# A change to a kernel

A Trainium2 kernel in raw Bass. Each change is traced through the code before it is run; then its result is given, and at the end why.

## The inputs

From the reference program:

~~~python
kernel_name = 'mk_gnn_preln_d4_gnn_r16_704b61'
~~~

The reference program's inputs, by name, type and shape:

~~~text
x: float32 [512, 512]
src: int32 [16384]
dst: int32 [16384]
edge_type_2: int32 [16384]
edge_weight: float32 [16384]
node_vec1: float32 [512, 1]
L0_gnn_W_gcn: float32 [2, 512, 512]
L0_gnn_b_gcn: float32 [2, 512]
L0_gnn_W_mlp: float32 [2, 512, 512]
L0_gnn_b_mlp: float32 [2, 512]
L1_gnn_f_w1: float32 [64, 16]
L1_gnn_f_b1: float32 [16]
L1_gnn_f_w2: float32 [16, 16]
L1_gnn_f_b2: float32 [16]
L1_gnn_s1_w: float32 [4, 16, 512]
L1_gnn_s1_b: float32 [4, 512]
L1_gnn_b1_w: float32 [4, 16, 512]
L1_gnn_b1_b: float32 [4, 512]
L1_gnn_wq: float32 [4, 512, 512]
L1_gnn_bq: float32 [4, 512]
L1_gnn_wk: float32 [4, 512, 512]
L1_gnn_bk: float32 [4, 512]
L1_gnn_wv: float32 [4, 512, 512]
L1_gnn_bv: float32 [4, 512]
L1_gnn_wo: float32 [4, 512, 512]
L1_gnn_bo: float32 [4, 512]
L1_gnn_s2_w: float32 [4, 16, 512]
L1_gnn_s2_b: float32 [4, 512]
L1_gnn_b2_w: float32 [4, 16, 512]
L1_gnn_b2_b: float32 [4, 512]
L1_gnn_m_w1: float32 [4, 512, 512]
L1_gnn_m_b1: float32 [4, 512]
L1_gnn_m_w2: float32 [4, 512, 512]
L1_gnn_m_b2: float32 [4, 512]
L2_gnn_W: float32 [512, 512]
L2_gnn_b: float32 [512]
L2_gnn_diffusion_weights: float32 [4]
L3_gnn_basis1: float32 [30, 512, 512]
L3_gnn_att1: float32 [2, 30]
L3_gnn_gate_w1: float32 [2, 512, 1]
L3_gnn_root1: float32 [512, 512]
L3_gnn_bias1: float32 [512]
L3_gnn_basis2: float32 [30, 512, 512]
L3_gnn_att2: float32 [2, 30]
L3_gnn_gate_w2: float32 [2, 512, 1]
L3_gnn_root2: float32 [512, 512]
L3_gnn_bias2: float32 [512]
~~~

## The kernel

This version passes the check below. Parts that the changes do not touch are left out, as marked.

~~~python
from contextlib import ExitStack
import concourse.bass as bass
from concourse import mybir
ALU = mybir.AluOpType
ACT = mybir.ActivationFunctionType
AX = mybir.AxisListType
F32 = mybir.dt.float32
F32R = mybir.dt.float32r
I32 = mybir.dt.int32
I16 = mybir.dt.int16
U8 = mybir.dt.uint8
P = 128
NODES = 512
D = 512
NT = NODES // P
# ... lines 16 to 21 left out
SLOTS = 4
HEADS = 4
DH = D // HEADS
BLOCKS = 4
FREQS = 32
PERIOD = 16
# ... lines 28 to 34 stand in the diff
UNITS = SHIFTS // PAIR
SET_ROWS = QUADS * SHIFTS
SETS0 = (D - 2 * P) // SET_ROWS
SETS1 = (D - P) // SET_ROWS
SETS = SETS0 + SETS1
EARLY_SETS = 5
STEPS = 3
# ... lines 42 to 47 left out
class Tiles:
    def __init__(self, names, base, banks=None):
        self.at = {n: j for j, n in enumerate(names)}
        self.base, self.n, self.banks = base, len(names), banks
        self.end = base + len(names)
    def bank(self, name):
        return self.banks[name] if self.banks else self.at[name] % RING
def l1_order():
# ... lines 56 to 62 left out
        o += PT(h - 1) + ([("v", 3)] if h == 1 else []) + scores(h) + [("PV", h - 1)]
        if h + 1 < HEADS:
            o += [("q", h + 1), ("k", h + 1)]
    o += PT(HEADS - 1) + [("PV", HEADS - 1)]
    o += [("o", 0), ("o", 1)] + ln("b", 0) + ln("b", 1) + [("o", 2), ("Tb", 0), ("Tb", 1)] + ln("b", 2)
# ... lines 68 to 74 stand in the diff
            return ctx.enter_context(nc.sbuf_tensor(name, shape, dt))
        def sem(name):
            return top.enter_context(nc.semaphore(name))
        pre = Tiles(["tab", "flag", "z1", "z2"], 0, {"tab": 0, "flag": 1, "z1": 0, "z2": 0})
        mid = Tiles(["deg", "dinv"], pre.end)
        n0 = Tiles([(s, l, t) for l in range(2) for s in ("G", "U", "H") for t in range(4)], mid.end)
        cnt = Tiles([("C", j) for j in range(NT)], n0.end)
        order1 = l1_order()
        n1 = Tiles(order1, cnt.end)
        assert n1.n % RING == 0
        PER = n1.n
        n2 = Tiles([("T", t) for t in range(4)] + [("A", k, t) for k in range(STEPS + 1) for t in range(4)],
                   n1.base + BLOCKS * PER)
        n3 = Tiles([("T", t) for t in range(4)]
                   + [n for l in range(2) for n in [("g", l)] + [("Z", l, r, t) for r in range(2) for t in range(4)]
                      + [("R", l, t) for t in range(4)]], n2.end)
# ... lines 91 to 93 left out
        HI1 = e
        names1 = [n for n in order1 if n[0] in ("Ta", "v", "q", "k", "PT", "PV", "Tb", "M")]
        hi1 = {n: j for j, n in enumerate(names1)}
        PERH = len(names1)
        hi2, e = highs([n for n in n2.at if n[0] == "T" or n[1] < STEPS], HI1 + BLOCKS * PERH)
# ... lines 99 to 105 stand in the diff
        stk = sb("stk", [P, NODES], F32R)
        bias_rows = sb("bias_rows", [P, D], F32R)
        rowno = sb("rowno", [P, 1], I32)
        minus_odd = sb("minus_odd", [P, 1])
        minus_low = sb("minus_low", [P, 1])
# ... lines 111 to 122 left out
        dw = sb("dw", [P, STEPS + 1])
        rdw = sb("rdw", [P, STEPS, NT])
        gw = sb("gw", [P, 2, KT, 2])
        gwh = sb("gwh", [P, 2, KT, 2], F32R)
        gwl = sb("gwl", [P, 2, KT, 2], F32R)
        ge = sb("ge", [P, 2 * NT])
# ... lines 129 to 140 stand in the diff
        cg = ExitStack()
        craw = sb("craw", [P, 2, D], ctx=cg)
# ... lines 143 to 148 stand in the diff
        CT = [sb(f"CT{r}", [P, NT, NODES], I16, ctx=ec) for r in range(2)]
        ec2 = ExitStack()
        eint = sb("eint", [P, 3, P], I32, ctx=ec2)
        ewt = sb("ewt", [P, P], ctx=ec2)
        efl = sb("efl", [P, 3, P], ctx=ec2)
# ... lines 154 to 181 left out
        ec2.close()
# ... lines 183 to 191 left out
        bas = sb("bas", [P, BSLOTS, D], ctx=ec)
        macc = sb("macc", [P, 2, D], ctx=ec)
        ec.close()
        c1 = ExitStack()
        xl = sb("xl", [P, NT, D], ctx=c1)
# ... lines 197 to 205 left out
        PT_l = sb("PT_l", [P, NT, NODES], F32R, ctx=c1)
        oT_h = sb("oT_h", [P, HEADS, NODES], F32R, ctx=c1)
        oT_l = sb("oT_l", [P, HEADS, NODES], F32R, ctx=c1)
        c1.close()
        cc = ExitStack()
# ... lines 211 to 222 stand in the diff
        acc2 = sb("acc2", [P, NT, D], ctx=c2)
        c2.close()
        c3 = ExitStack()
        Z_h = sb("Z_h", [P, 2, NT, D], F32R, ctx=c3)
        Z_l = sb("Z_l", [P, 2, NT, D], F32R, ctx=c3)
# ... lines 228 to 231 left out
        c3y = ExitStack()
        y3 = sb("y3", [P, NT, D], ctx=c3y)
        c3y.close()
# ... lines 235 to 237 left out
        c3.close()
# ... lines 239 to 249 left out
        tile_taken = sem("tile_taken")
# ... lines 251 to 254 left out
        dst_ready = sem("dst_ready")
        onehot_ready = sem("onehot_ready")
        scaled_ready = sem("scaled_ready")
        onehot_used = sem("onehot_used")
        pass_ready = sem("pass_ready")
# ... lines 260 to 268 stand in the diff
        set_taken = sem("set_taken")
        set_stored = sem("set_stored")
        emb_step = sem("emb_step")
        emb_act = sem("emb_act")
        deg_step = sem("deg_step")
        deg_act = sem("deg_act")
        deg_pool = sem("deg_pool")
        cnt_step = sem("cnt_step")
# ... lines 277 to 301 left out
        l2_step = sem("l2_step")
# ... lines 303 to 311 left out
        W2 = W1 + 6 * BLOCKS
# ... lines 313 to 324 left out
        def block_weight(i, j):
            return l1[("wv", "wq", "wk", "wo", "m_w1", "m_w2")[j]][bass.ds(i, 1)].rearrange("a (t p) n -> p (a t) n", p=P)
        def weight_source(w):
            if w < W1:
                return rows(l0[("W_gcn", "W_mlp")[w % 2]][w // 2])
            if w < W2:
                return block_weight(*divmod(w - W1, 6))
            if w == W2:
                return rows(l2["W"])
            l, j = divmod(w - W3, 3)
            return rows(mix_d[l, j]) if j < 2 else rows(l3["root"][l])
# ... lines 336 to 338 left out
        def _(sp):
            for t, d in enumerate((src_d, dst_d, type_d)):
                sp.dma_start(eint[:, t, :], d.rearrange("(t p) -> t p", p=P)).then_inc(edges_loaded, 16)
            sp.dma_start(ewt[:], w_d.rearrange("(t p) -> t p", p=P)).then_inc(edges_loaded, 16)
            sp.dma_start(x[:], rows(x_d)).then_inc(x_loaded, 16)
            sp.wait_ge(const_ready, 1)
            n_small = [0]
            def small(dst, src):
                sp.dma_start(dst, src, allow_slow_non_contiguous=True).then_inc(small_loaded, 16)
                n_small[0] += 1
            for l in range(2):
                small(att[:, l, :], l3["att"][l].rearrange("(a r) b -> a (r b)", a=1).broadcast_to([P, 2 * BASES]))
                for i in range(QUADS):
                    c = SHIFTS - 1 + i * SHIFTS
                    small(att_shift[i * BASES:(i + 1) * BASES, l, c:c + SET_ROWS + 1:SET_ROWS], l3["att"][l].rearrange("r b -> b r"))
            for l in range(2):
                for r in range(2):
                    small(gw[:, l, :, r], l3["gate_w"][l][r, :, 0].rearrange("(k p) -> p k", p=P))
            vecs = [l0["b_gcn"][0:1], l0["b_mlp"][0:1], l0["b_gcn"][1:2], l0["b_mlp"][1:2]]
            vecs += [b.rearrange("(a d) -> a d", a=1) for b in (l2["b"], l3["bias"][0], l3["bias"][1])]
            for j, v in enumerate(vecs):
                small(bias_raw[2 * j:2 * j + 2, :], v.broadcast_to([2, D]))
            small(noise[:], noise_d.rearrange("n a -> a n").broadcast_to([2 * FREQS, NODES]))
            small(fw1[:], l1["f_w1"])
            small(fb1[:], l1["f_b1"].rearrange("(c a) -> c a", a=1))
            for g in range(3):
                small(fw2[:, 32 * g:32 * g + COND], l1["f_w2"])
                small(cb[32 * g:32 * g + COND, :], l1["f_b2"].rearrange("(c a) -> c a", a=1))
            small(dw[:], l2["dw"].rearrange("(a d) -> a d", a=1).broadcast_to([P, STEPS + 1]))
            assert n_small[0] == SMALL
            def load_cond(b, n, ready):
                if ready is not None:
                    sp.wait_ge(cond_ready, ready)
                for k in range(2):
                    w_, b_ = l1[("s", "b")[k] + f"{n + 1}_w"], l1[("s", "b")[k] + f"{n + 1}_b"]
                    for g in range(3):
                        sp.dma_start(craw[32 * g:32 * g + COND, k, :],
                                     w_[bass.ds(b, 1)].rearrange("a c d -> (a c) d")).then_inc(cond_loaded, 16)
                    sp.dma_start(craw[96:98, k, :], b_[bass.ds(b, 1)].broadcast_to([2, D])).then_inc(cond_loaded, 16)
            sp.wait_ge(cond_clear, 1)
# ... lines 379 to 385 left out
            def load_unit(t, q, s):
                if not (isinstance(q, int) and isinstance(t, int) and t == q == 0):
                    sp.wait_ge(quad_used, t * UNITS + (q * 2 + (s - 1)))
                first, apart = first_row(t)
                for i in range(QUADS):
                    src = l3["basis"][layer(t)][:, bass.ds(first + (q * (2 * PAIR) + (s * PAIR + i * apart)), PAIR), :]
                    sp.dma_start(quad[i * BASES:(i + 1) * BASES, s, :, :], src).then_inc(quad_loaded[s], 16)
            def load_pair(t, q):
                for s in range(2):
                    load_unit(t, q, s)
            def store_set(t):
                sp.wait_ge(set_taken, t + 1)
                for r in range(2):
                    for i in range(QUADS):
                        part, (first, apart) = (r * QUADS + i) * SHIFTS, first_row(t)
                        sp.dma_start(mix_d[layer(t), r, bass.ds(first + i * apart, SHIFTS), :], mixed[part:part + SHIFTS, :]
                                     ).then_inc(set_stored, 16)
            def bases(c, g):
                l, k = PIECES[c]
# ... lines 405 to 415 stand in the diff
            def next_groups(count):
                for c, g in groups[:count]:
                    bases(c, g)
                    if g == GROUPS - 1:
                        store_mix(c)
                del groups[:count]
            pairs = [(t, q) for t in range(1, EARLY_SETS) for q in range(UNITS // 2)]
            def next_pair():
                load_pair(*pairs.pop(0))
            load_pair(0, 0)
            load_pair(0, 1)
            next_groups(1)
            load_pair(0, 2)
            load_pair(0, 3)
# ... lines 430 to 439 left out
            sp.wait_ge(pass_act, 2 * NT)
            sp.wait_ge(pass_dve, NT)
            for r in range(2):
                sp.dma_start(ct_d[r], CT[r][:]).then_inc(ct_stored, 16)
            store_set(1)
            for count in GROUPS_MID:
                next_groups(count)
                next_pair()
            for k, count in enumerate(GROUPS_0):
                next_groups(count)
                if k == 2:
                    store_set(2)
                next_pair()
            def load_biases(i):
# ... lines 454 to 459 stand in the diff
                load_pair(t, 1)
# ... lines 461 to 475 stand in the diff
            store_set(3)
            while pairs:
                next_groups(1)
# ... lines 479 to 498 stand in the diff
            sp.wait_ge(out_stored, 16 * NT)
        @block.gpsimd
        def _(pool):
            g = nc.gpsimd
            for clear in (att_shift, bias_raw, fw2, cb, craw, braw, ones, half, zero_l, minus_low, minus_loww, ident, quarter):
# ... lines 504 to 562 left out
            with pool.Fori(0, BLOCKS - 1) as i:
                block_lows(i, False)
            block_lows(BLOCKS - 1, True)
# ... lines 566 to 574 left out
        def _(act):
# ... lines 576 to 583 left out
                    act.wait_ge(tile_ready, freed)
                a.activation(wh[s][:], wraw[r][:], ACT.Copy).then_inc(weight_hi, 1)
            def hw(w):
                late = (W3, W3 + 3)
                high_weight(w, slot(w), w % 2, w // 2, last_use(w - 3) + 1 if w >= 3 else None,
# ... lines 589 to 595 stand in the diff
            def take_set(t):
                if not (isinstance(t, int) and t == 0):
                    act.wait_ge(set_stored, t * (16 * 2 * QUADS))
                act.wait_ge(quad_used, t * UNITS + UNITS)
                a.activation(mixed[:], mix_ps[:], ACT.Copy).then_inc(set_taken, 1)
            def bank(T, name):
                return ring[:, T.bank(name), :]
            def high(T, base, name, out, func=ACT.Copy, **kw):
                act.wait_ge(tile_ready, base + (T.at[name] + 1))
                src = bank(T, name)
                if len(out.shape) == 3:
                    src = src.rearrange("p (a b) -> p a b", a=out.shape[1])
                a.activation(out, src, func, **kw).then_inc(hi_ready, 1)
# ... lines 609 to 614 left out
            def turn(m, q, bits):
                with act.If(((bits >> q) & 1) > 0):
                    for u in range(BODY):
                        n = q * BODY + (m * ET + u)
                        act.wait_ge(dst_ready, n + 1)
                        s, e = u % SLOTS, bass.ds(q * BODY + u, 1)
# ... lines 621 to 626 left out
            for m in range(NT):
                bits = act.value_load(turn_bits[0:1, m:m + 1], min_val=0, max_val=2 ** TURNS - 1)
                with act.Fori(0, TURNS // SPAN) as g:
                    with act.If(((bits >> (g * SPAN)) & (2 ** SPAN - 1)) > 0):
                        with act.Fori(0, SPAN) as q:
# ... lines 632 to 667 left out
                    a.activation(slope[:, t % 2, :], bank(n0, ("H", l, t)), ACT.Copy, scale=0.01).then_inc(slope_ready, 1)
                    if l == 0:
                        act.wait_ge(leaky_ready, t + 1)
                        a.activation(hb_h[1][:, t, :], hv[:, t % 2, :], ACT.Copy).then_inc(hi_ready, 1)
            for j in range(NT):
# ... lines 673 to 679 stand in the diff
                    high(n1, b, name, out, func)
                def hwi(j, freed):
                    if last:
                        hw(W1 + 6 * i + j)
                    else:
# ... lines 685 to 751 left out
            with act.Fori(0, BLOCKS - 1) as i:
                block_highs(i, False)
            block_highs(BLOCKS - 1, True)
# ... lines 755 to 759 left out
            for k in range(1, STEPS):
# ... lines 761 to 764 left out
            take_set(SETS - 1)
# ... lines 766 to 788 left out
        def _(dve):
# ... lines 790 to 798 left out
            def low(T, base, name, hi_count, out, hi, func=None, scalar=None):
                dve.wait_ge(hi_ready, hi_count + 1)
                src = bank(T, name)
                if len(out.shape) == 3:
                    src = src.rearrange("p (a b) -> p a b", a=out.shape[1])
                if func is None:
                    v.tensor_tensor(out, src, f(hi), ALU.subtract).then_inc(tile_taken, 1)
                else:
                    v.scalar_tensor_tensor(out, src, scalar, f(hi), func, ALU.subtract).then_inc(tile_taken, 1)
# ... lines 808 to 811 left out
            def norm_stats(src, t, n):
                v.bn_stats(stats[:, t, :], src).then_inc(ln_stats, 1)
# ... lines 814 to 817 left out
                v.tensor_scalar(ve[:, t:t + 1], mv[:, t, 1:2], EPS, None, ALU.add).then_inc(ln_var, 1)
            def normalise(out, src, t, n):
                dve.wait_ge(ln_rstd, n + 1)
                v.tensor_scalar(out, src, mv[:, t, 0:1], rstd[:, t:t + 1], ALU.subtract, ALU.mult).then_inc(ln_xn, 1)
# ... lines 822 to 830 left out
            v.scalar_tensor_tensor(turn_of[:, 2, :], turn_of[:, 0, :], BODY - 1.0, turn_of[:, 1, :], ALU.is_le, ALU.mult
# ... lines 832 to 835 left out
            v.tensor_tensor(turn_hit[:], tile_hit[:].unsqueeze(2).broadcast_to([P, NT, TURNS]),
                            turn_of[:, 2, :].unsqueeze(1).broadcast_to([P, NT, TURNS]), ALU.mult).then_inc(table_ready, 1)
# ... lines 838 to 844 left out
            v.scalar_tensor_tensor(turn_hit[:].rearrange("p m q -> p (m q)"), bank(pre, "flag")[:, 0:NT * TURNS], 1.0,
                                   pow2[:].rearrange("p m q -> p (m q)"), ALU.min, ALU.mult).then_inc(tile_taken, 1)
# ... lines 847 to 850 left out
            def selectors_and_angles():
                v.tensor_scalar(selv[:, 1, :, :], selv[:, 0, :, :], 0.0, None, ALU.is_ge).then_inc(sel_step, 1)
                dve.wait_ge(sel_step, 1)
                v.scalar_tensor_tensor(sel[:].rearrange("p a b -> p (a b)"), selv[:, 0, :, :].rearrange("p a b -> p (a b)"), 1.0,
                                       selv[:, 1, :, :].rearrange("p a b -> p (a b)"), ALU.is_le, ALU.mult).then_inc(sel_step, 1)
                v.tensor_scalar(rowno[:], rowno[:], 1, None, ALU.bitwise_and).then_inc(sel_step, 1)
                dve.wait_ge(sel_step, 3)
                v.tensor_scalar(minus_odd[:], rowno[:], -1.0, None, ALU.mult).then_inc(sel_step, 1)
# ... lines 859 to 862 left out
                v.scalar_tensor_tensor(bias_rows[:], f(bias_rows[:]), minus_odd[:], bias_raw[:], ALU.mult, ALU.add).then_inc(sel_step, 1)
                v.tensor_tensor(gwl[:], gw[:], f(gwh[:]), ALU.subtract).then_inc(sel_step, 1)
                v.tensor_scalar(noise[:], noise[:], freq[:], 1.0 / PERIOD, ALU.mult, ALU.mult).then_inc(emb_step, 1)
                dve.wait_ge(emb_step, 1)
                v.tensor_scalar(noise[:], noise[:], quarter[:], None, ALU.add).then_inc(emb_step, 1)
                dve.wait_ge(emb_step, 2)
                v.tensor_scalar(rnd[:], noise[:], MAGIC, MAGIC, ALU.add, ALU.subtract).then_inc(emb_step, 1)
                dve.wait_ge(emb_step, 3)
                v.tensor_tensor(noise[:], noise[:], rnd[:], ALU.subtract).then_inc(emb_step, 1)
            def silu_argument():
                ready(pre, pre.base, "z1")
                v.tensor_scalar(sil[1][:], bank(pre, "z1")[0:COND, :], fb1[:], None, ALU.add).then_inc(tile_taken, 1)
            def silu():
                dve.wait_ge(emb_act, 2)
                v.tensor_scalar(sil[0][:], sil[0][:], 1.0, None, ALU.add).then_inc(emb_step, 1)
# ... lines 878 to 880 left out
                v.tensor_tensor(sil[0][:], sil[0][:], sil[1][:], ALU.mult).then_inc(emb_step, 1)
            def stack_conditioning():
                xn_c = selv[:, 0, 0:NT, :].rearrange("p a b -> p (a b)")
                ready(pre, pre.base, "z2")
                v.tensor_scalar(xn_c, bank(pre, "z2"), cb[:], None, ALU.add).then_inc(tile_taken, 1)
# ... lines 886 to 888 left out
                v.scalar_tensor_tensor(stk[:], f(stk[:]), minus_low[:], xn_c, ALU.mult, ALU.add).then_inc(emb_step, 1)
            def split_cond(n, count):
                dve.wait_ge(cond_loaded, count * 128 + 128)
                v.tensor_copy(cond[:, 2 * n:2 * n + 2, :], craw[:]).then_inc(cond_hi, 1)
                dve.wait_ge(cond_hi, count + 1)
                v.scalar_tensor_tensor(cond[:, 2 * n:2 * n + 2, :], f(cond[:, 2 * n:2 * n + 2, :]), minus_loww[:], craw[:],
                                       ALU.mult, ALU.add).then_inc(cond_ready, 1)
            v.engine_nop().then_inc(basis_used, BSLOTS)
            def mix_at(c, g, s):
# ... lines 898 to 913 stand in the diff
                for c, g, s in matrices[:count]:
                    mix_at(c, g, s)
                del matrices[:count]
            def turn(m, q, bits):
                with dve.If(((bits >> q) & 1) > 0):
                    for u in range(BODY):
                        n = q * BODY + (m * ET + u)
                        s, e = u % SLOTS, bass.ds(q * BODY + u, 1)
# ... lines 922 to 924 left out
                        for r in range(scaled_by_act(u), 4):
                            v.tensor_scalar(ohd[:, s, r, :], cols, dstT[:, e], scales[r][:, e], ALU.is_equal, ALU.mult)
# ... lines 927 to 932 left out
            def some_turns(m, g, bits):
                with dve.If(((bits >> (g * SPAN)) & (2 ** SPAN - 1)) > 0):
                    with dve.Fori(0, SPAN) as q:
# ... lines 936 to 940 left out
            for m in range(NT):
                bits = dve.value_load(turn_bits[0:1, m:m + 1], min_val=0, max_val=2 ** TURNS - 1)
                with dve.Fori(0, TURNS // SPAN) as g:
# ... lines 944 to 948 left out
                mix(BSLOTS)
# ... lines 950 to 958 left out
            mix(MIX_MID[0])
# ... lines 960 to 967 left out
            mix(MIX_MID[1])
            dve.wait_ge(deg_pool, 1)
            v.scalar_tensor_tensor(dg[:, 3, :], dg[:, 0, :], 0.0, dg[:, 2, :], ALU.is_gt, ALU.mult).then_inc(deg_step, 1)
            dve.wait_ge(deg_step, 2)
            for j in range(NT):
                v.tensor_scalar(diag[:, j, :], ident[:], dg[:, 3, j:j + 1], None, ALU.mult).then_inc(deg_step, 1)
            mix(MIX_MID[2])
# ... lines 975 to 978 left out
            for m in range(NT):
                v.scalar_tensor_tensor(Araw[:, m, :], Araw[:, m, :], dg[:, 3, m:m + 1], D2[:], ALU.mult, ALU.mult).then_inc(deg_step, 1)
# ... lines 981 to 983 left out
            for l in range(2):
                gb, ub = 1 - l, l
                for m in range(KT):
                    low(n0, n0.base, ("G", l, m), hi0[("G", l, m)], hb_l[gb][:, m, :], hb_h[gb][:, m, :])
                    mix(MIX_G[m])
                for m in range(KT):
                    low(n0, n0.base, ("U", l, m), hi0[("U", l, m)], hb_l[ub][:, m, :], hb_h[ub][:, m, :])
                    mix(MIX_G[m])
                for t in range(NT):
# ... lines 993 to 998 left out
                    else:
                        v.tensor_tensor(x[:, t, :], x[:, t, :], hv[:, t % 2, :], ALU.add).then_inc(tile_taken, 1)
                    mix(MIX_H[t])
            step = [0]
            def counted(ins):
                step[0] += 1
                ins.then_inc(cnt_step, 1)
                return step[0]
            for j in range(NT):
                ready(cnt, cnt.base, ("C", j))
                if j:
                    dve.wait_ge(cnt_step, CNT * j)
                C = bank(cnt, ("C", j))
                counted(v.tensor_scalar(ctmp[0][:], C, 0.0, NOEDGE, ALU.is_equal, ALU.mult))
                counted(v.tensor_scalar(ctmp[1][:], C, 1.0, None, ALU.max))
                top_c = counted(v.reduce_max(rowsum[:, 1, j:j + 1], C, AX.X))
                v.tensor_tensor(ctmp[2][:], C, Csum[:, j, :], ALU.add).then_inc(tile_taken, 1)
                dve.wait_ge(cnt_step, top_c)
# ... lines 1017 to 1019 left out
                dve.wait_ge(cnt_step, one)
                d = ctmp[2][:, j * P:(j + 1) * P]
                loop = counted(v.tensor_tensor(d, d, ident[:], ALU.add))
                dve.wait_ge(cnt_step, loop)
                total = counted(v.reduce_sum(rowsum[:, 0, j:j + 1], ctmp[2][:], AX.X))
                counted(v.tensor_copy(adj[:, j, :], ctmp[2][:]))
                dve.wait_ge(cnt_step, total)
                counted(v.reciprocal(rinv[:, j:j + 1], rowsum[:, 0, j:j + 1]))
                mix(MIX_CNT[j])
# ... lines 1029 to 1035 stand in the diff
            for t in range(NT):
                norm_stats(x[:, t, :], t, NT + t)
            for t in range(NT):
                normalise(xl[:, t, :], x[:, t, :], t, NT + t)
                dve.wait_ge(ln_xn, NT + t + 1)
                v.tensor_scalar(xl[:, t, :], xl[:, t, :], 0.0, None, ALU.max).then_inc(xl_ready, 1)
# ... lines 1042 to 1045 left out
            with dve.Fori(0, BLOCKS) as i:
# ... lines 1047 to 1053 left out
                def conditioned(s, t):
# ... lines 1055 to 1057 left out
                    v.scalar_tensor_tensor(yp[:, t, :], xl[:, t, :], mv[:, t, 0:1], bank(n1, ("S" + s, t)), ALU.subtract,
                                           ALU.mult).then_inc(tile_taken, 1)
# ... lines 1060 to 1062 left out
                    v.scalar_tensor_tensor(yp[:, t, :], yp[:, t, :], rstd[:, t:t + 1], bank(n1, ("B" + s, t)), ALU.mult,
                                           ALU.add).then_inc(tile_taken, 1)
# ... lines 1065 to 1069 left out
                def residual(name, t):
                    ready(n1, b, (name, t))
                    v.tensor_tensor(xl[:, t, :], xl[:, t, :], bank(n1, (name, t)), ALU.add).then_inc(tile_taken, 1)
                def masked(h):
                    if h == 1:
                        dve.wait_ge(x_stored, 16)
                    for j in range(NT):
                        ready(n1, b, ("s", h, j))
                        hold()
                        v.tensor_tensor_reduce(out=probs_of[h % 2][:, j, :], in0=bank(n1, ("s", h, j)), in1=mask[:, j, :],
                                               scale=-SCALE, scalar=3e38, op0=ALU.add, op1=ALU.min,
                                               accum_out=nmin[:, h % 2, j:j + 1]).then_inc(tile_taken, 1)
                def inverse_sums(h):
# ... lines 1083 to 1086 left out
                    v.tensor_tensor(rden[:, h % 2, :], rden[:, h % 2, :], hasedge[:], ALU.mult).then_inc(rden_ready, 1)
                def query(h):
                    lo(("q", h), qk_l[:, 0, :], qk_h[:, 0, :])
                def key(h):
                    lo(("k", h), qk_l[:, 1, :], qk_h[:, 1, :])
                def probs_T(h):
                    for m in range(NT):
# ... lines 1094 to 1099 stand in the diff
                dve.wait_ge(braw_loaded, i * 96 + 96)
                v.tensor_copy(brow[:], braw[:]).then_inc(brow_hi, 1)
                dve.wait_ge(brow_hi, i + 1)
                v.scalar_tensor_tensor(brow[:], f(brow[:]), minus_odd[:], braw[:], ALU.mult, ALU.add).then_inc(brow_ready, 1)
                conditioned("a", 2)
                transposed("a", 1)
                value(0)
                conditioned("a", 3)
# ... lines 1108 to 1116 stand in the diff
                query(1)
                key(1)
                for h in range(1, HEADS):
# ... lines 1120 to 1128 stand in the diff
                probs_T(HEADS - 1)
                mean_value(HEADS - 1)
                nb = i * 8 + 12
                for t in range(2):
                    residual("o", t)
# ... lines 1134 to 1140 left out
                        transposed("b", 0)
                        transposed("b", 1)
                    conditioned("b", t)
                for t in range(2, NT):
                    transposed("b", t)
# ... lines 1146 to 1154 stand in the diff
                v.tensor_tensor(x[:, t, :], x[:, t, :], xl[:, t, :], ALU.add).then_inc(l2_step, 1)
            dve.wait_ge(ln_rstd, 44)
            for t in range(NT):
                dve.wait_ge(l2_step, STEPS + t + 1)
                norm_stats(x[:, t, :], t, 44 + t)
            for t in range(NT):
# ... lines 1161 to 1167 stand in the diff
            base = STEPS + NT + 1
            for t in range(NT):
                dve.wait_ge(hi_ready, hi2[("A", 0, t)] + 1)
                v.tensor_scalar(acc2[:, t, :], bank(n2, ("A", 0, t)), dw[:, 0:1], None, ALU.mult).then_inc(l2_step, 1)
                low(n2, n2.base, ("A", 0, t), hi2[("A", 0, t)], cur_l[:, 0, t, :], cur_h[:, 0, t, :])
            for k in range(1, STEPS + 1):
                for t in range(NT):
                    name = ("A", k, t)
                    if k < STEPS:
# ... lines 1177 to 1179 left out
                    dve.wait_ge(l2_step, base + 4 * (k - 1) + t + 1)
                    ins = v.scalar_tensor_tensor(acc2[:, t, :], bank(n2, name), rdw[:, k - 1, t:t + 1], acc2[:, t, :], ALU.mult, ALU.add)
                    if k < STEPS:
                        ins.then_inc(l2_step, 1)
                        low(n2, n2.base, name, hi2[name], cur_l[:, k % 2, t, :], cur_h[:, k % 2, t, :], func=ALU.mult,
# ... lines 1185 to 1187 left out
            for t in range(NT):
                taken(n2, n2.base, ("A", STEPS, t))
                v.scalar_tensor_tensor(x[:, t, :], acc2[:, t, :], 0.0, x[:, t, :], ALU.max, ALU.add).then_inc(l2_step, 1)
            base += 4 * STEPS
            for t in range(NT):
                dve.wait_ge(l2_step, base + t + 1)
                norm_stats(x[:, t, :], t, 48 + t)
            for t in range(NT):
                normalise(y3[:, t, :], x[:, t, :], t, 48 + t)
                dve.wait_ge(ln_xn, 3 * NT + t + 1)
                v.tensor_scalar(y3[:, t, :], y3[:, t, :], 0.0, None, ALU.max).then_inc(y_ready, 1)
# ... lines 1199 to 1205 stand in the diff
            for l in range(2):
                dve.wait_ge(gate_exp, l + 1)
                v.tensor_scalar(gate[:], ge[:], 1.0, None, ALU.add).then_inc(tile_taken, 1)
                taken(n3, n3.base, ("g", l))
                v.reciprocal(gate[:], gate[:]).then_inc(gate_step, 1)
                dve.wait_ge(gate_step, l + 1)
                for r in range(2):
                    for t in range(NT):
# ... lines 1214 to 1221 stand in the diff
                        low(n3, n3.base, name, hi3[name], hT_l[1][:, t, :], hT_h[1][:, t, :], func=ALU.max, scalar=0.0)
                    else:
                        ready(n3, n3.base, name)
                        v.tensor_tensor(x[:, t, :], x[:, t, :], bank(n3, name), ALU.add).then_inc(tile_taken, 1)
        @block.tensor
        def _(pe):
# ... lines 1228 to 1253 left out
            def mix_product(t, j):
                u = j // PAIR
                if j == 0 and not (isinstance(t, int) and t == 0):
                    pe.wait_ge(set_taken, t)
                if j % PAIR == 0:
                    pe.wait_ge(quad_loaded[u % 2], t * (UNITS // 2 * 16 * QUADS) + (u // 2 + 1) * 16 * QUADS)
                layer = 0 if isinstance(t, int) and t < SETS0 else 1
                ins = te.matmul(mix_ps[:], att_shift[0:QUADS * BASES, layer, SHIFTS - 1 - j:SHIFTS - 1 - j + P],
                                quad[0:QUADS * BASES, u % 2, j % PAIR, :], start=j == 0, stop=j == SHIFTS - 1)
                if j % PAIR == PAIR - 1:
                    ins.then_inc(quad_used, 1)
            early = [(t, j) for t in range(EARLY_SETS) for j in range(SHIFTS)]
            late = [(t, j) for t in range(EARLY_SETS + BLOCKS, SETS) for j in range(SHIFTS)]
            def mix_products(which, count):
                for t, j in which[:count]:
                    mix_product(t, j)
                del which[:count]
# ... lines 1271 to 1296 left out
            for m in range(NT):
# ... lines 1298 to 1309 left out
                with pe.Fori(0, TURNS // SPAN) as g:
                    with pe.If(((bits >> (g * SPAN)) & (2 ** SPAN - 1)) > 0):
                        with pe.Fori(0, SPAN) as q:
# ... lines 1313 to 1377 left out
            with pe.Fori(0, BLOCKS) as i:
# ... lines 1379 to 1390 left out
                    tile(("S" + s, t), [(stk[:, t * P:(t + 1) * P], cond[:, 2 * n, :])])
# ... lines 1392 to 1396 left out
                def part(out, pairs, first=False, last=False):
                    for n, (l, r) in enumerate(pairs):
                        ins = te.matmul(out, l, r, start=first and n == 0, stop=last and n == len(pairs) - 1)
# ... lines 1400 to 1406 left out
                def value(t, w):
                    done(("Ta", t))
                    out = begin(n1, b, ("v", t))
                    part(out, [p for k in range(KT) for p in three(cols(yT_h, k, t), cols(yT_l, k, t), w[0][:, k, :], w[1][:, k, :])],
                         first=True)
# ... lines 1412 to 1429 left out
                def mean_value(h):
# ... lines 1431 to 1433 left out
                    for m in range(NT):
                        done(("PT", h, m))
                        last = part(out, three(cols(vm_h, m, h), cols(vm_l, m, h), PT_h[:, m, :], PT_l[:, m, :]),
                                    first=m == 0, last=m == NT - 1)
                    last.then_inc(tile_ready, 1)
                def hidden(m, half, w):
# ... lines 1440 to 1443 left out
                    ins = part(out[:, c], pairs, first=True, last=True)
# ... lines 1445 to 1448 left out
                block_products = list(range(SHIFTS))
                def mix_in_block(count):
                    for j in block_products[:count]:
                        mix_product(i + EARLY_SETS, j)
                    del block_products[:count]
                condition("a", 0)
                condition("a", 1)
                mix_in_block(4)
# ... lines 1457 to 1465 left out
                mix_in_block(2)
# ... lines 1467 to 1472 left out
                for h in range(1, HEADS):
                    if h <= 2:
                        mix_in_block(2)
# ... lines 1476 to 1485 left out
                for t in range(2):
                    early[t] = begin(n1, b, ("o", t))
                    part(early[t], [bias_to_rows(3, brow)] + head(t, 0) + head(t, 1), first=True)
# ... lines 1489 to 1492 left out
                mix_in_block(2)
                mean_value(HEADS - 1)
                mix_in_block(2)
# ... lines 1496 to 1500 left out
                for t in range(2, NT):
                    rows_product("o", t, oT_h, oT_l, w, 3)
                    if t == 2:
                        mix_in_block(2)
# ... lines 1505 to 1519 left out
                for t in range(NT):
                    out = begin(n1, b, ("X", t))
                    part(out, [bias_to_rows(5, brow)], first=True)
# ... lines 1523 to 1539 left out
            pe.wait_ge(l2_step, STEPS + NT + 1)
            for k in range(1, STEPS + 1):
# ... lines 1542 to 1544 left out
                for t in range(NT):
                    multiply(begin(n2, B, ("A", k, t)), [p for m in range(NT) for p in
                             ((cols(adj_r, m, t), cur_h[:, c, m, :]), (cols(adj_r, m, t), cur_l[:, c, m, :]))]).then_inc(tile_ready, 1)
            B = n3.base
            assert not late
# ... lines 1550 to 1580 left out
                        pairs += [p for r in range(2) for t in range(NT) for p in
                                  three(C_h[:, r, t, m * P:(m + 1) * P], C_l[:, r, t, m * P:(m + 1) * P], Z_h[:, r, t, :], Z_l[:, r, t, :])]
                    multiply(begin(n3, B, ("R", l, m)), pairs).then_inc(tile_ready, 1)
SMALL = 2 + 2 * QUADS + 4 + 7 + 1 + 2 + 6 + 1
CNT = 10
MIX_MID = (3, 3, 0)
# ... lines 1587 to 1593 stand in the diff
_L1 = ["f_w1", "f_b1", "f_w2", "f_b2", "s1_w", "s1_b", "b1_w", "b1_b", "wq", "bq", "wk", "bk", "wv", "bv", "wo", "bo",
       "s2_w", "s2_b", "b2_w", "b2_b", "m_w1", "m_b1", "m_w2", "m_b2"]
_L2 = ["W", "b", "diffusion_weights"]
_L3 = [f"{n}{l}" for l in (1, 2) for n in ("basis", "att", "gate_w", "root", "bias")]
_INS = (["x", "src", "dst", "edge_type_2", "edge_weight", "node_vec1"] + [f"L0_gnn_{n}" for n in _L0]
        + [f"L1_gnn_{n}" for n in _L1] + [f"L2_gnn_{n}" for n in _L2] + [f"L3_gnn_{n}" for n in _L3])
def kernel(**inputs):
    import numpy as _np
    import concourse.bacc as _bacc
    from concourse import mybir as _mybir
    from concourse.bass_utils import run_bass_kernel_spmd as _run
    nc = _bacc.Bacc("TRN2", target_bir_lowering=False, num_devices=1)
    arrays, d = {}, {}
    for name in _INS:
        a = _np.ascontiguousarray(inputs[name])
        arrays[f"in_{name}"] = a
# ... lines 1610 to 1621 stand in the diff
~~~

## The check

Each version is built for the chip and then run in the instruction-level simulator with its race detector on. The run must end, and the outputs must be finite and agree with the reference within bounds. A version can fail by a data race, a semaphore race, a deadlock, NaN or inf, wrong values, a read of memory that it has not written, or a refusal by the build. The simulator fills memory that was never written with NaN and refuses most reads of bytes that still belong to an earlier tile. The race detector takes semaphore waits and drains, with what follows from them, as order. Queue order serves between TensorE's matmuls and transposes, except in the row-tile case below; on another engine it does not order a compute instruction's write after an earlier compute instruction's read, whatever the distance. It also counts as data races, when nothing orders them, two engines on one PSUM bank and 32-partition quadrant, reads included; two matmuls from different row tiles of one tiling mode into one bank and quadrant; and two Pool instructions in which different Q7 cores both read or both write the same 16 partitions, the cores being counted from each operand's start partition. A wait on an engine's compute instruction covers its earlier compute instructions. Most reads of SBUF or PSUM bytes last written under another tensor's name are refused, padding included.

## Change 1, to the kernel above

~~~diff
--- before.py
+++ after.py
@@ -28,7 +28,8 @@
 COND = 16
 BASES = 30
 BSLOTS = 3
-PIECES = ((0, 0), (0, 1), (1, 3))
+PIECES = ((0, 0), (0, 1))
+CSLOTS = 2
 QUADS = 4
 SHIFTS = 16
 PAIR = 2
@@ -68,7 +69,7 @@
     o += [("o", 3)] + ln("b", 3) + [("Tb", 2), ("Tb", 3)]
     o += [("M", m) for m in range(KT)] + [("X", t) for t in range(NT)]
     return o
-def program(nc, x_d, src_d, dst_d, type_d, w_d, noise_d, l0, l1, l2, l3, out_d, mix_d, ct_d, x_s):
+def program(nc, x_d, src_d, dst_d, type_d, w_d, noise_d, l0, l1, l2, l3, out_d, mix_d, ct_d, adj_d, x_s):
     top = ExitStack()
     with top:
         def sb(name, shape, dt=F32, ctx=top):
@@ -99,7 +100,6 @@
         hi3, e = highs([n for n in n3.at if n[0] in ("T", "Z") or (n[0] == "R" and n[1] == 0)], e)
         x = sb("x", [P, NT, D])
         mask = sb("mask", [P, NT, NODES])
-        adj = sb("adj", [P, NT, NODES], U8)
         ident = sb("ident", [P, P])
         ones = sb("ones", [P, P])
         sel = sb("sel", [P, 7, P], F32R)
@@ -129,12 +129,8 @@
         gate = sb("gate", [P, 2 * NT])
         att = sb("att", [P, 2, 2 * BASES])
         att_shift = sb("att_shift", [P, 2, SHIFTS - 1 + P])
-        mixing = ExitStack()
-        quad = sb("quad", [P, 2, PAIR, D], ctx=mixing)
-        mixed = sb("mixed", [P, D], ctx=mixing)
-        mixing.close()
-        bas1 = sb("bas1", [P, BSLOTS, D])
-        macc1 = sb("macc1", [P, 2, D])
+        quad = sb("quad", [P, 2, PAIR, D])
+        mixed = sb("mixed", [P, D])
         wraw = [sb(f"wraw{s}", [P, KT, D]) for s in range(2)]
         wh = [sb(f"wh{s}", [P, KT, D], F32R) for s in range(3)]
         wl = [sb(f"wl{s}", [P, KT, D], F32R) for s in range(3)]
@@ -143,6 +139,8 @@
         cond = sb("cond", [P, 4, D], F32R, ctx=cg)
         braw = sb("braw", [P, D], ctx=cg)
         brow = sb("brow", [P, D], F32R, ctx=cg)
+        colbas = sb("colbas", [P, CSLOTS, P], ctx=cg)
+        colacc = sb("colacc", [P, 2, P], ctx=cg)
         ec = ExitStack()
         Araw = sb("Araw", [P, NT, NODES], ctx=ec)
         Csum = sb("Csum", [P, NT, NODES], ctx=ec)
@@ -211,12 +209,14 @@
         Cskip = sb("Cskip", [P, 3 * NT, NODES], ctx=cc)
         ctmp = [sb(f"ctmp{i}", [P, NODES], ctx=cc) for i in range(4)]
         rowsum = sb("rowsum", [P, 2, NT], ctx=cc)
+        adj = sb("adj", [P, NT, NODES], U8, ctx=cc)
         cc.close()
         cg.close()
         c2 = ExitStack()
         y2 = sb("y2", [P, NT, D], ctx=c2)
         y2T_h = sb("y2T_h", [P, KT, NODES], F32R, ctx=c2)
         y2T_l = sb("y2T_l", [P, KT, NODES], F32R, ctx=c2)
+        adj_back = sb("adj_back", [P, NT, NODES], U8, ctx=c2)
         adj_r = sb("adj_r", [P, NT, NODES], F32R, ctx=c2)
         cur_h = sb("cur_h", [P, 2, NT, D], F32R, ctx=c2)
         cur_l = sb("cur_l", [P, 2, NT, D], F32R, ctx=c2)
@@ -260,9 +260,13 @@
         pass_act = sem("pass_act")
         pass_dve = sem("pass_dve")
         ct_stored = sem("ct_stored")
+        adj_stored = sem("adj_stored")
+        adj_loaded = sem("adj_loaded")
         ct_loaded = sem("ct_loaded")
         basis_loaded = [sem(f"basis_loaded{s}") for s in range(BSLOTS)]
         basis_used = sem("basis_used")
+        col_loaded = [sem(f"col_loaded{s}") for s in range(CSLOTS)]
+        col_used = sem("col_used")
         mix_stored = sem("mix_stored")
         quad_loaded = [sem(f"quad_loaded{s}") for s in range(2)]
         quad_used = sem("quad_used")
@@ -405,11 +409,11 @@
                 for s in range(BSLOTS):
                     sp.wait_ge(basis_used, g * BSLOTS + (c * BASES + (s + 1)))
                     src = l3["basis"][l][bass.ds(g * BSLOTS + s, 1), k * P:(k + 1) * P, :]
-                    sp.dma_start((bas, bas, bas1)[c][:, s, :], src.rearrange("a k n -> (a k) n")).then_inc(basis_loaded[s], 16)
+                    sp.dma_start(bas[:, s, :], src.rearrange("a k n -> (a k) n")).then_inc(basis_loaded[s], 16)
             def store_mix(c):
                 l, k = PIECES[c]
                 sp.wait_ge(basis_used, c * BASES + (BASES + BSLOTS))
-                sp.dma_start(mix_d[l, :, k * P:(k + 1) * P, :].rearrange("r p n -> p r n"), (macc, macc, macc1)[c][:]
+                sp.dma_start(mix_d[l, :, k * P:(k + 1) * P, :].rearrange("r p n -> p r n"), macc[:]
                              ).then_inc(mix_stored, 16)
             GROUPS = BASES // BSLOTS
             groups = [(c, g) for c in range(2) for g in range(GROUPS)]
@@ -454,6 +458,14 @@
                 for j, name in enumerate(("bv", "bq", "bk", "bo", "m_b1", "m_b2")):
                     sp.dma_start(braw[2 * j:2 * j + 2, :], l1[name][bass.ds(i, 1)].broadcast_to([2, D])
                                  ).then_inc(braw_loaded, 16)
+            def columns(i, g):
+                for s in range(CSLOTS):
+                    sp.wait_ge(col_used, i * BASES + (g * CSLOTS + (s + 1)))
+                    src = l3["basis"][1][bass.ds(g * CSLOTS + s, 1), D - P:D, bass.ds(i * P, P)]
+                    sp.dma_start(colbas[:, s, :], src.rearrange("a k n -> (a k) n")).then_inc(col_loaded[s], 16)
+            def column_groups(i, first, end):
+                with sp.Fori(first, end) as g:
+                    columns(i, g)
             def block_loads(i, nxt, last):
                 t = i + EARLY_SETS
                 load_cond(nxt, 0, i * 2 + 2)
@@ -461,15 +473,23 @@
                 if not last:
                     sp.wait_ge(brow_ready, i + 1)
                     load_biases(nxt)
+                column_groups(i, 1, 4)
                 load_pair(t, 2)
                 load_cond(nxt, 1, i * 2 + 3)
+                column_groups(i, 4, 9)
                 load_pair(t, 3)
+                column_groups(i, 9, BASES // CSLOTS)
                 if last:
                     sp.wait_ge(tile_taken, n1.base + i * PER + n1.at[("PT", HEADS - 1, NT - 1)] + 1)
                     sp.dma_start(x[:], rows(x_s)).then_inc(x_loaded, 16)
                 if not last:
                     load_pair(t + 1, 0)
+                sp.wait_ge(col_used, i * BASES + (BASES + CSLOTS))
+                sp.dma_start(mix_d[1, :, D - P:D, bass.ds(i * P, P)].rearrange("r p n -> p r n"), colacc[:]).then_inc(mix_stored, 16)
                 store_set(t)
+                if not last:
+                    sp.wait_ge(mix_stored, i * 16 + (16 * len(PIECES) + 16))
+                    columns(i + 1, 0)
             load_biases(0)
             sp.wait_ge(tile_taken, n0.end)
             sp.dma_start(rows(x_s), x[:]).then_inc(x_stored, 16)
@@ -479,20 +499,22 @@
                 next_pair()
             next_groups(len(groups))
             load_pair(EARLY_SETS, 0)
+            columns(0, 0)
             store_set(EARLY_SETS - 1)
+            sp.wait_ge(cnt_step, CNT * NT)
+            sp.dma_start(adj_d, adj[:]).then_inc(adj_stored, 16)
             with sp.Fori(0, BLOCKS - 1) as i:
                 block_loads(i, i + 1, False)
             block_loads(BLOCKS - 1, BLOCKS - 1, True)
             sp.wait_ge(tile_taken, n2.base)
-            for q in range(UNITS // 2):
+            load_pair(SETS - 1, 0)
+            sp.wait_ge(l2_step, STEPS + NT)
+            sp.dma_start(adj_back[:], adj_d).then_inc(adj_loaded, 16)
+            for q in range(1, UNITS // 2):
                 load_pair(SETS - 1, q)
             for r in range(2):
                 sp.dma_start(Cr[r][:], ct_d[r]).then_inc(ct_loaded, 16)
             store_set(SETS - 1)
-            sp.wait_ge(set_stored, 16 * 2 * QUADS * SETS)
-            with sp.Fori(0, GROUPS) as k:
-                bases(2, k)
-            store_mix(2)
             for t in range(NT):
                 sp.wait_ge(tile_taken, n3.base + n3.at[("R", 1, t)] + 1)
                 sp.dma_start(out_d[t * P:(t + 1) * P, :], x[:, t, :]).then_inc(out_stored, 16)
@@ -589,7 +611,7 @@
                             weight_source(w + 1) if w + 1 < W3 + 6 and w + 1 not in late else None)
             def load_mixed(w):
                 l = (w - W3) // 3
-                act.wait_ge(mix_stored, 16 * (2 + l))
+                act.wait_ge(mix_stored, 16 * (len(PIECES), len(PIECES) + BLOCKS)[l])
                 act.wait_ge(set_stored, 16 * 2 * QUADS * (SETS0, SETS)[l])
                 act.wait_ge(weight_lo, w - 1)
                 act.dma_start(wraw[w % 2][:], weight_source(w)).then_inc(weight_loaded[w % 2], 16)
@@ -673,7 +695,8 @@
                 act.wait_ge(cnt_step, CNT * j + 2)
                 a.activation(ctmp[3][:], ctmp[1][:], ACT.Ln).then_inc(cnt_act, 1)
             take_set(EARLY_SETS - 1)
-            act.wait_ge(mix_stored, 16 * 2)
+            act.wait_ge(mix_stored, 16 * len(PIECES))
+            act.wait_ge(adj_stored, 16)
             def block_highs(i, last):
                 b = i * PER + n1.base
                 def hi(name, out, func=ACT.Copy):
@@ -898,16 +921,15 @@
                 n = c * BASES + g * BSLOTS + s
                 dve.wait_ge(basis_loaded[s], c * (16 * BASES // BSLOTS) + (g * 16 + 16))
                 dve.wait_ge(basis_used, n + BSLOTS)
-                pieces, sums = ((bas, macc), (bas, macc), (bas1, macc1))[c]
                 for r in range(2):
                     k = r * BASES + g * BSLOTS + s
                     coef = att[:, PIECES[c][0], k:k + 1]
                     if g == s == 0:
                         if c and r == 0:
                             dve.wait_ge(mix_stored, 16 * c)
-                        last = v.tensor_scalar(sums[:, r, :], pieces[:, s, :], coef, None, ALU.mult)
+                        last = v.tensor_scalar(macc[:, r, :], bas[:, s, :], coef, None, ALU.mult)
                     else:
-                        last = v.scalar_tensor_tensor(sums[:, r, :], pieces[:, s, :], coef, sums[:, r, :], ALU.mult, ALU.add)
+                        last = v.scalar_tensor_tensor(macc[:, r, :], bas[:, s, :], coef, macc[:, r, :], ALU.mult, ALU.add)
                 last.then_inc(basis_used, 1)
             matrices = [(c, g, s) for c in range(len(PIECES)) for g in range(BASES // BSLOTS) for s in range(BSLOTS)]
             def mix(count):
@@ -1029,7 +1051,8 @@
                 dve.wait_ge(cnt_act, j + 1)
                 counted(v.scalar_tensor_tensor(mask[:, j, :], ctmp[3][:], 1.0 / SCALE, ctmp[0][:], ALU.mult, ALU.add))
                 assert step[0] == CNT * (j + 1)
-            mix(len(matrices) - BASES)
+            mix(len(matrices))
+            v.engine_nop().then_inc(col_used, CSLOTS)
             dve.wait_ge(cnt_step, CNT * NT)
             for k in range(STEPS):
                 v.tensor_scalar(rdw[:, k, :], rinv[:], dw[:, k + 1:k + 2], None, ALU.mult).then_inc(l2_step, 1)
@@ -1094,6 +1117,21 @@
                         lo(("PT", h, m), PT_l[:, m, :], PT_h[:, m, :])
                 def mean_value(h):
                     lo(("PV", h), oT_l[:, h, :], oT_h[:, h, :])
+                order = list(range(BASES))
+                def mix_in_block(count):
+                    for n in order[:count]:
+                        dve.wait_ge(col_loaded[n % CSLOTS], i * (16 * BASES // CSLOTS) + (n // CSLOTS * 16 + 16))
+                        if n:
+                            dve.wait_ge(col_used, i * BASES + (n + CSLOTS))
+                        for r in range(2):
+                            coef = att[:, 1, r * BASES + n:r * BASES + n + 1]
+                            if n == 0:
+                                last = v.tensor_scalar(colacc[:, r, :], colbas[:, n % CSLOTS, :], coef, None, ALU.mult)
+                            else:
+                                last = v.scalar_tensor_tensor(colacc[:, r, :], colbas[:, n % CSLOTS, :], coef, colacc[:, r, :],
+                                                              ALU.mult, ALU.add)
+                        last.then_inc(col_used, 1)
+                    del order[:count]
                 conditioned("a", 0)
                 conditioned("a", 1)
                 transposed("a", 0)
@@ -1108,9 +1146,12 @@
                 transposed("a", 2)
                 value(1)
                 transposed("a", 3)
+                mix_in_block(2)
                 query(0)
                 key(0)
+                mix_in_block(2)
                 value(2)
+                mix_in_block(4)
                 split_cond(0, i * 2 + 2)
                 masked(0)
                 inverse_sums(0)
@@ -1120,9 +1161,12 @@
                     probs_T(h - 1)
                     if h == 1:
                         value(3)
+                    mix_in_block(1)
                     masked(h)
+                    mix_in_block(1)
                     mean_value(h - 1)
                     inverse_sums(h)
+                    mix_in_block(1)
                     if h + 1 < HEADS:
                         query(h + 1)
                         key(h + 1)
@@ -1146,9 +1190,13 @@
                 for m in range(KT):
                     lo(("M", m), vm_l[:, m, :], vm_h[:, m, :], func=ALU.max, scalar=0.0)
                 split_cond(1, i * 2 + 3)
+                mix_in_block(4)
                 for t in range(NT):
                     residual("X", t)
                     stats_of(i * 8 + (16 + t), "X", t)
+                    if t < NT - 1:
+                        mix_in_block(3)
+                assert not order
             dve.wait_ge(tile_taken, n2.base)
             dve.wait_ge(x_loaded, 32)
             for t in range(NT):
@@ -1161,7 +1209,8 @@
                 normalise(y2[:, t, :], x[:, t, :], t, 44 + t)
                 dve.wait_ge(ln_xn, 2 * NT + t + 1)
                 v.tensor_scalar(y2[:, t, :], y2[:, t, :], 0.0, None, ALU.max).then_inc(y_ready, 1)
-            v.tensor_copy(adj_r[:], adj[:]).then_inc(l2_step, 1)
+            dve.wait_ge(adj_loaded, 16)
+            v.tensor_copy(adj_r[:], adj_back[:]).then_inc(l2_step, 1)
             for t in range(NT):
                 c = slice(t * P, (t + 1) * P)
                 low(n2, n2.base, ("T", t), hi2[("T", t)], y2T_l[:, :, c], y2T_h[:, :, c])
@@ -1199,7 +1248,6 @@
             for t in range(NT):
                 c = slice(t * P, (t + 1) * P)
                 low(n3, n3.base, ("T", t), hi3[("T", t)], hT_l[0][:, :, c], hT_h[0][:, :, c])
-            mix(MIX_3[0])
             for r in range(2):
                 dve.wait_ge(c_hi, r + 1)
                 v.tensor_tensor(C_l[:, r, :, :], Cr[r][:], f(C_h[:, r, :, :]), ALU.subtract).then_inc(c_ready, 1)
@@ -1214,8 +1262,6 @@
                         name = ("Z", l, r, t)
                         low(n3, n3.base, name, hi3[name], Z_l[:, r, t, :], Z_h[:, r, t, :], func=ALU.mult,
                             scalar=gate[:, 2 * t + r:2 * t + r + 1])
-                        mix(MIX_3[1 + r])
-                mix(len(matrices))
                 for t in range(NT):
                     name = ("R", l, t)
                     if l == 0:
@@ -1587,7 +1633,6 @@
 MIX_G = (2, 2, 1, 2)
 MIX_H = (1, 1, 0, 2)
 MIX_CNT = (1, 1, 1, 1)
-MIX_3 = (6, 2, 2)
 GROUPS_MID = (1, 1)
 GROUPS_0 = (2, 2, 2, 1, 2, 3)
 _L0 = ["W_gcn", "b_gcn", "W_mlp", "b_mlp"]
@@ -1610,12 +1655,13 @@
         d[name] = nc.dram_tensor(f"in_{name}", a.shape, _mybir.dt.from_np(a.dtype), kind="ExternalInput").ap()
     out = nc.dram_tensor("out", (NODES, D), _mybir.dt.float32, kind="ExternalOutput").ap()
     mix_d = nc.dram_tensor("mix_scratch", (2, 2, D, D), _mybir.dt.float32).ap()
+    adj_d = nc.dram_tensor("adjacency_scratch", (P, NT, NODES), _mybir.dt.uint8).ap()
     ct_d = nc.dram_tensor("count_scratch", (2, P, NT, NODES), _mybir.dt.int16).ap()
     x_s = nc.dram_tensor("row_scratch", (NODES, D), _mybir.dt.float32).ap()
     l0 = {n: d[f"L0_gnn_{n}"] for n in _L0}
     l1 = {n: d[f"L1_gnn_{n}"] for n in _L1}
     l2 = {"W": d["L2_gnn_W"], "b": d["L2_gnn_b"], "dw": d["L2_gnn_diffusion_weights"]}
     l3 = {n: [d[f"L3_gnn_{n}{l}"] for l in (1, 2)] for n in ("basis", "att", "gate_w", "root", "bias")}
-    program(nc, d["x"], d["src"], d["dst"], d["edge_type_2"], d["edge_weight"], d["node_vec1"], l0, l1, l2, l3, out, mix_d, ct_d, x_s)
+    program(nc, d["x"], d["src"], d["dst"], d["edge_type_2"], d["edge_weight"], d["node_vec1"], l0, l1, l2, l3, out, mix_d, ct_d, adj_d, x_s)
     r = _run(nc, [arrays], core_ids=[0])
     return r.results[0]["out"]
~~~

### Trace

1. The hunks, in order.
- Constants: `PIECES` loses `(1, 3)`; `CSLOTS = 2`. `program` gains `adj_d`.
- SBUF: `adj` moves from `top` to `cc`. `quad` and `mixed` become plain top tensors; `bas1` and `macc1` go. `colbas` and `colacc` join `cg`, and `adj_back` joins `c2`.
- Semaphores: `adj_stored`, `adj_loaded`, `col_loaded[2]`, `col_used`.
- SP: `bases` and `store_mix` use only `bas` and `macc`. New are `columns`, `column_groups`, a per-block `colacc` store, an `adj` store and reload, and a moved `load_pair(SETS - 1, 0)`. The closing `bases(2, k)` loop goes.
- ACT: `load_mixed` thresholds change, and a wait on `adj_stored` is added.
- DVE: `mix_at` is simplified, `col_used` is primed with a nop, 30 matrices per block go through `mix_in_block`, `adj_r` comes from `adj_back`, and the layer-3 mixes go.
- Host: `MIX_3` goes, `adjacency_scratch` is added.

2. Coverage. SET_ROWS = 4*16 = 64, SETS0 = 4, SETS1 = 6, SETS = 10. Layer 1's sets cover rows 0 to 383. Rows 384 to 511 come from `columns`, block i handling columns 128i to 128i+127. Four blocks cover 512 columns. Each basis slice is [128,128], and DMA fills all of `colbas[:, s, :]`. Every element is therefore written before it is read.

3. `col_used` arithmetic. The nop adds 2, then each matrix adds 1. `columns(i, g)` waits for `i*30 + 2g + s + 1`. For i=0, g=0 that is 1 and 2, met by the nop. For g=1, s=0 it is 3, matrix 0 done. For i=1, g=0, s=0 it is 31, matrix 28 of block 0 done, which used slot 0. For g=14, s=1 in block 3 it is 120, matrix 27 done. `col_loaded[s]` rises by 15*16 = 240 a block; DVE waits for `i*240 + n//2*16 + 16`. A slot's next load follows its use, so no two loads of one semaphore are in flight.

4. Accumulator dependence. Matrix n waits for `col_used >= 30i + n + 2`, exactly its predecessor's completion. At n=0 it skips this wait. Can it overwrite `colacc` while the previous block's store reads? SP issues `columns(i + 1, 0)` only after `mix_stored >= 16*i + 48`: 48 after block 0 and 80 after block 2. DVE's wait on that load carries the order. The reuse between blocks closes.

5. Counts in a DVE block: 2+2+4 = 8, three heads of 3 make 17, then 4 makes 21, then 3*3 makes 30. `assert not order` holds.

6. Deadlock in `block_loads`? Groups 1 to 3 need matrix 5, reached in the 4-mix after `value(2)`; group 0 is preloaded. `load_pair(t, 2)` waits for `quad_used` 8t+3 and 8t+4, given by PE products up to 7, the last at the start of head 1. That precedes DVE's matrix 8. Groups 4 to 8 need matrix 15, reached after `masked(3)`; PE's products 8 to 11 rely on pair 2, already loaded. `load_pair(t, 3)` then serves products 12 to 15. Groups 9 to 14 finish at the `X` residuals, whose weights ACT loads. `load_cond(nxt, 1, ...)` stands before group 4, so `split_cond(1, ...)` is served. No cycle appears in the printed lines.

7. The adjacency round trip. SP waits `cnt_step >= CNT * NT` before storing. ACT waits `adj_stored` before its block highs; DVE's low writes follow those. `conditioned` can write `yp` before ACT's wait. Its address is in left-out lines, so an overlap with the new `adj` cannot be shown. For the reload, `adj_back` starts 24 KiB into `c2`: `y2` 0-8, `y2T_h` 8-16, `y2T_l` 16-24, `adj_back` 24-26. `cg` holds `craw` 0-4, `cond` 4-12, `braw` 12-14, `brow` 14-16, `colbas` 16-17, `colacc` 17-18; `c1` then starts with `xl` 18-26. `adj_back` thus overlies `xl[:, 3]`. SP waits `l2_step >= 7`: three `rdw` writes and four `x += xl`. The last `xl` read is complete. DVE waits `adj_loaded` before reading under the new name.

8. Does the reload stall set 9? `load_pair(9, 0)` needs 71 and 72 uses, given by set 8. DVE reaches `l2_step` 7 without PE's layer-2 tiles. SP goes on to pair 1, so this closes.

9. `mix_stored`: two full pieces and four column stores give 96. `load_mixed` waits for 32 or 96. The 96 covers every column store before layer 1's mix is read from DRAM.

10. Space. The top loses 2 KiB of `adj`, and `cg` gains 1+1 KiB. `c1` and `ec` keep their absolute addresses. `c2` grows from 72 to 74 KiB, below `c1`'s extent. The place of `Cr` beside the longer `c2` is in left-out lines and is left open.

11. Who reads `colacc` last? In block 3, SP waits `col_used >= 122`, then issues
`sp.dma_start(mix_d[1, :, D - P:D, ...], colacc[:]).then_inc(mix_stored, 16)`.
The wait on `mix_stored` is inside `if not last:`, so it is absent here. From step 7, `colacc` at 17-18 KiB lies inside `y2T_l` at 16-24. Its first row k=0 spans 16-18 KiB, and columns 256 to 511 of that row are the bytes of `colacc`. DVE's `low(n2, n2.base, ("T", t), ..., y2T_l[:, :, c], ...)` writes them at t = 2 and 3.

12. Is that DVE write ordered after the DMA's read?
- `col_used` says only that DVE finished producing.
- `tile_taken >= n2.base` and `x_loaded >= 32` concern other work.
- `adj_loaded >= 16` belongs to a later SP DMA. The DMA page of the Trainium skill says completion is not FIFO per issuing engine, and gives the semaphore as the ordering an author has. Within one queue of one SDMA engine it does say an earlier descriptor has finished reading when a later one completes. The check, however, takes semaphore waits and drains as order, and the store's own increment reaches no wait on this path.
- `hi_ready` for T comes from ACT. Its wait for 96 is in `load_mixed` of layer 1, which also needs `set_stored` for all ten sets. `take_set(SETS - 1)` stands after the `for k in range(1, STEPS)` work of ACT, well after the T highs.
- `store_set(8)` increments `set_stored`, a different DMA's semaphore.

The write-after-read pair stays open. Before the change `bas1` and `macc1` were top tensors that nothing overlaid, so no such wait was needed.

13. Ranking. The block-3 store of `colacc` against DVE's write of `y2T_l` for T 2 lacks a semaphore edge whatever the timing. Values would probably be right, since the store is issued long before. The column counters, adjacency reload and queue order otherwise close. The forecast is that the race detector reports `colacc`/`y2T_l`. The remaining doubt is whether it credits later completion on the same queue with finished reads.

Verdict before the run: it fails with a data race (chance of passing: 17 in 100).

### Result

The version passed the check.

## Why change 1 passed

A near version failed with a data race:

~~~text
RaceCondition: Single-core race (core 0)
WRITE(adj_back) without proper synchronization with prior op READ(xl) which is DVE instruction #1601, but this WRITE is only synchronized with DVE instructions through #1593. The current op is SDMA packets on HWDGE queue of SP (qSPDynamicHW) engines 0,1,2,3,4,5,6,7,8,9,10,11,12,13,14,15 (#691 on engine 0).
Prior Instruction I-4900 : DVE TensorTensor out=[dt.float32@x_set+1536:[[2048, 128], [1, 512]]] in=[dt.float32@x_set+1536:[[2048, 128], [1, 512]], dt.float32@xl_set+1536:[[2048, 128], [1, 512]]] op=AluOpType.add  update:S[l2_step]++1
[cut]
~~~

From that version to this one:

~~~diff
--- before.py
+++ after.py
@@ -508,6 +508,8 @@
             block_loads(BLOCKS - 1, BLOCKS - 1, True)
             sp.wait_ge(tile_taken, n2.base)
+            load_pair(SETS - 1, 0)
+            sp.wait_ge(l2_step, STEPS + NT)
             sp.dma_start(adj_back[:], adj_d).then_inc(adj_loaded, 16)
-            for q in range(UNITS // 2):
+            for q in range(1, UNITS // 2):
                 load_pair(SETS - 1, q)
             for r in range(2):
~~~

The riskiest place is the layer-2 memory laid over the old `cg` and `c1` buffers.

`adj_back` (24 to 26 KiB from the base of `cg`) lies on the fourth row tile of `xl` (18 to 26 KiB). In the near version, SP issued the reload after only `sp.wait_ge(tile_taken, n2.base)`. Its message says this covers DVE through #1593, while the `x += xl` add for the last tile is #1601. Here `sp.wait_ge(l2_step, STEPS + NT)` waits for 7: three `rdw` writes and four adds, so #1601's counterpart is complete. `load_pair(SETS - 1, 0)` is issued first, so that pair does not wait behind the new line.

The last `colacc` store is closed too, though it has no wait on `mix_stored` before the bytes are reused. The `adj_back` load follows it on SP's queue, and DVE executes `dve.wait_ge(adj_loaded, 16)` before writing `y2T_l`. Both DMAs have 128 partitions outermost, so both use 16 engines. The skill's DMA page states the deciding rule: within one queue of one SDMA engine, a later descriptor's completion guarantees that earlier ones have finished reading. The pass fits a checker that credits this; no run isolates it.

On a chip. No chip run of this version is shown, and a pass in the simulator leaves that open.

The trace in hindsight. Step 12 went wrong. It stated the page's read-completion guarantee, then set it aside with "the store's own increment reaches no wait on this path". It assumed that a store's source is released only by that store's own semaphore. The non-FIFO warning it cited concerns a later DMA on fewer engines, and does not forbid this inference.

The printed code gave the missing facts: `colacc[:]` goes to a `p r n` destination and `adj_back[:]` comes from `(P, NT, NODES)`, each with 128 partitions outermost, hence k = 16 on the same SP queue. `dve.wait_ge(adj_loaded, 16)` precedes the `y2T_l` writes, so every engine has finished reading `colacc`.

Step 13 repeated the error with "lacks a semaphore edge whatever the timing", whereas `adj_loaded` is that edge. Step 7 did find the near version's overlap and closed it with the right line. The byte layout and the counts in steps 2 to 11 recount correctly. Step 12 was also wrong that nothing overlaid `bas1` and `macc1`: `mixing.close()` stood before them, so their 6 and 4 KiB lay on the 8 and 2 KiB of `quad` and `mixed`. The removed wait on `set_stored` for all sets stood before that reuse.

To carry over. When SBUF read by a DMA store is reused, check whether a waited-for later DMA on the same queue covers all the store's engines: its completion implies the earlier reads are finished. When a reload lands in reused memory, check that the issuer's waits cover the last compute read of those bytes.
